# A change to a kernel

A Trainium2 kernel in raw Bass. Each change is traced through the code before it is run; then its result is given, and at the end why.

## The inputs

From the reference program:

~~~python
kernel_name = 'mk_gnn_resnorm_d2_gnn_r32_7be6f5'
~~~

The reference program's inputs, by name, type and shape:

~~~text
x: float32 [50000, 128]
src: int32 [50000]
dst: int32 [50000]
edge_attr_128: float32 [50000, 128]
L0_gnn_Wm1: float32 [256, 256]
L0_gnn_bm1: float32 [256]
L0_gnn_Wm2: float32 [256, 128]
L0_gnn_bm2: float32 [128]
L0_gnn_Wn: float32 [256, 128]
L0_gnn_bn: float32 [128]
L1_gnn_WQ: float32 [128, 128]
L1_gnn_WK: float32 [128, 128]
L1_gnn_WV: float32 [128, 128]
L1_gnn_WE: float32 [128, 128]
L1_gnn_gamma1: float32 [128]
L1_gnn_beta1: float32 [128]
L1_gnn_gamma2: float32 [128]
L1_gnn_beta2: float32 [128]
L1_gnn_W1: float32 [128, 256]
L1_gnn_b1: float32 [256]
L1_gnn_W2: float32 [256, 128]
L1_gnn_b2: float32 [128]
~~~

## The kernel

This version passes the check below. Parts that the changes do not touch are left out, as marked.

~~~python
from contextlib import ExitStack
import concourse.bass as bass
from concourse import mybir
F32 = mybir.dt.float32
I32 = mybir.dt.int32
I16 = mybir.dt.int16
ALU = mybir.AluOpType
ACT = mybir.ActivationFunctionType
AX = mybir.AxisListType
P = 128
D = 128
ROWS = 8
BLOCK = P * ROWS
HALF = BLOCK // 2
TILES = 4
GROUP = P * TILES
SPANS = (1, 2, 2, 3)
FIRST = (0, 1, 3, 5)
# ... lines 19 to 27 stand in the diff
LN_EPS = 1e-5
# ... lines 29 to 31 left out
NOT_KEPT, KEPT, KEPT_LATE = range(3)
def rows_of(table, first, n=BLOCK, rows=ROWS):
    return table[bass.ds(first, n), :].rearrange("(p r) c -> p (r c)", r=rows)
def window_of(table, base, j):
    return table[bass.ds(base, SPANS[j] * P), :].rearrange("(p c) f -> p (c f)", c=SPANS[j])
def chunks_of(j):
    return slice(FIRST[j], FIRST[j] + SPANS[j])
# ... lines 39 to 41 left out
def loop(eng, first, end):
    if end > first:
        yield first
    if end > first + 1:
        with eng.Fori(first + 1, end) as i:
            yield i
def gate(g, eng):
    eng.sem_inc(g.gates[eng.engine], 1)
class Graph:
    def __init__(self, nc, ctx, args):
# ... lines 52 to 75 left out
        self.N = self.x.shape[0]
# ... lines 77 to 90 left out
        assert self.N % ROWS == 0 and self.BLOCKS % 2 == 1 and self.BLOCKS > 2
        assert self.GROUPS == 2 * self.BLOCKS and 0 < self.TAIL_EDGES < P
        assert self.FILL_ROW < self.NP and self.N >= WINDOW
# ... lines 94 to 100 stand in the diff
        self.turned_table = dram("turned_table", (self.BLOCKS * P, BLOCK))
        self.offset_table = dram("offset_table", (self.EP,))
        self.near_table = dram("near_table", (self.EP,), I16)
        self.base_table = dram("base_table", (self.GROUPS * TILES,), I32)
        def sb(name, shape, dt=F32):
            return ctx.enter_context(nc.sbuf_tensor(name, shape, dt))
# ... lines 107 to 126 left out
        self.bases = sb("bases", [1, self.GROUPS * TILES], I32)
        self.windowed = sb("windowed", [1, 1], I32)
        self.window_row = sb("window_row", [P, CHUNKS])
        self.window_col = sb("window_col", [P, CHUNKS, P])
        self.earlier = sb("earlier", [P, P])
# ... lines 132 to 134 left out
def setup(g):
    nc = g.nc
    G = g.GROUPS
    with ExitStack() as ctx:
        def sb(name, shape, dt=F32):
            return ctx.enter_context(nc.sbuf_tensor(name, shape, dt))
        sems = []
        def sem(name):
            sems.append(nc.alloc_semaphore(name))
            return sems[-1]
# ... lines 145 to 149 left out
        ones = sb("ones", [P, P])
        edge_rows = sb("edge_rows", [P, 2, GROUP], I32)
        edge_rows_f = sb("edge_rows_f", [P, 2, GROUP])
        base_rows = sb("base_rows", [P, TILES])
        base_rows_i = sb("base_rows_i", [P, TILES], I32)
        offsets = sb("offsets", [P, GROUP])
        near_offsets = sb("near_offsets", [P, GROUP], I16)
        beyond = sb("beyond", [P, GROUP])
# ... lines 158 to 166 stand in the diff
        ps_offsets = ctx.enter_context(nc.psum_tensor("ps_offsets", [P, TILES, P], F32))
        ps_misses = ctx.enter_context(nc.psum_tensor("ps_misses", [P, 1], F32))
        ps_edges = ctx.enter_context(nc.psum_tensor("ps_edges", [P, 2, TILES, P], F32))
        ps_turn = ctx.enter_context(nc.psum_tensor("ps_turn", [P, 512], F32))
        ps_fold = ctx.enter_context(nc.psum_tensor("ps_fold", [P, 512], F32))
        filled = sem("filled")
        ones_ready = sem("ones_ready")
        ident_ready = sem("ident_ready")
        ends_loaded = sem("ends_loaded")
        window_rows_made = sem("window_rows_made")
# ... lines 177 to 182 stand in the diff
        misses_ready = sem("misses_ready")
        misses_summed = sem("misses_summed")
        weights_loaded = sem("weights_loaded")
        ends_converted = sem("ends_converted")
        ends_turned = sem("ends_turned")
        dst_clipped = sem("dst_clipped")
        rows_ready = sem("rows_ready")
# ... lines 190 to 268 left out
        def _(pe):
            pe.wait_ge(ident_ready, 1)
            pe.wait_ge(ends_converted, 1)
            for k in range(2):
                for j in range(TILES):
                    last = pe.transpose(ps_edges[:, k, j, 0:G], edge_rows_f[0:G, k, j * P:(j + 1) * P],
                                        g.ident[0:G, 0:G])
            last.then_inc(ends_turned, 1)
            pe.wait_ge(offsets_ready, 1)
# ... lines 278 to 286 stand in the diff
                last = pe.transpose(ps_turn[:, m * D:(m + 1) * D], Wm2_rows[:, m, :], g.ident[:, :])
# ... lines 288 to 294 left out
        def _(dve):
# ... lines 296 to 313 left out
            for j in range(TILES):
                cols = slice(j * P, (j + 1) * P)
                dve.tensor_scalar(beyond[0:G, cols], offsets[0:G, cols], float(SPANS[j] * P - 1), None,
                                  ALU.is_gt).then_inc(misses_ready, 1)
            dve.wait_ge(misses_ready, 4)
            dve.scalar_tensor_tensor(out=outside[0:G, :], in0=offsets[0:G, :], scalar=0.0, in1=beyond[0:G, :],
                                     op0=ALU.is_lt, op1=ALU.max).then_inc(misses_ready, 1)
            dve.wait_ge(misses_ready, 5)
# ... lines 322 to 337 stand in the diff
            dve.wait_ge(ends_turned, 2)
            dve.tensor_copy(g.offset_col[:, :, :].rearrange("p g t -> p t g"), ps_offsets[:, :, 0:G])
# ... lines 340 to 346 left out
            dve.tensor_copy(by_tile[:, TILES:2 * TILES, :], clipped[:, :, :])
# ... lines 348 to 353 stand in the diff
    nc = g.nc
    with ExitStack() as ctx:
        def sb(name, shape, dt=F32):
            return ctx.enter_context(nc.sbuf_tensor(name, shape, dt))
        sems = []
        def sem(name):
            sems.append(nc.alloc_semaphore(name))
            return sems[-1]
# ... lines 362 to 364 left out
        ones = sb("ones_a", [P, P])
        spare_i = sb("spare_i", [P, TILES], I32)
        spare = sb("spare", [P, TILES])
        ps_turn = [ctx.enter_context(nc.psum_tensor(f"ps_turn_a{h}", [P, 512], F32)) for h in range(2)]
        ps_sum = [ctx.enter_context(nc.psum_tensor(f"ps_sum_a{h}", [P, 512], F32)) for h in range(2)]
# ... lines 370 to 381 left out
            def load(n, i, b, last, kept):
                sp.wait_ge(x_turned[b][1], i)
                gate(g, sp)
                if last:
                    for a, z in pieces:
                        sp.dma_start(x_in[b][a:z, :], rows_of(g.x, n * BLOCK + a * ROWS, (z - a) * ROWS)
                                     ).then_inc(x_loaded[b], 16)
                else:
                    sp.dma_start(block_of(g, kept, n, x_in[b]), rows_of(g.x, n * BLOCK)).then_inc(x_loaded[b], 16)
# ... lines 391 to 468 left out
        def sb(name, shape):
            return ctx.enter_context(nc.sbuf_tensor(f"{name}_u{k}", shape, F32))
# ... lines 471 to 474 left out
        ps_sum = [ctx.enter_context(nc.psum_tensor(f"ps_sum_u{k}{h}", [P, 512], F32)) for h in range(2)]
# ... lines 476 to 483 left out
            def load(n, i, b):
                sp.wait_ge(s["h_turned"][b][1], i + slot0[b])
                gate(g, sp)
                sp.dma_start(sums_in[b][:, :], rows_of(g.sums[k % 2], n * BLOCK)).then_inc(s["sums_loaded"][b], 16)
# ... lines 488 to 535 left out
def in_its_form(g, eng, general, windowed):
    flag = eng.value_load(g.windowed[0:1, 0:1], min_val=0, max_val=1)
    with eng.If(flag > 0):
        windowed(eng)
    with eng.Else():
        general(eng)
def gather_rows_of(g, s, pool, b, j, gathers):
    for into, table, index in gathers(b, j):
# ... lines 544 to 546 left out
def scatter_tile(g, s, pool, b, j, scatter):
    table, index, rows_in = scatter(b, j)
    pool.indirect_dma_start(out=table, out_offset=bass.IndirectOffsetOnAxis(ap=index, axis=0),
                            in_=rows_in, in_offset=None, compute_op=ALU.add).then_inc(s["scattered"][b][j], 16)
def scatter_in_turn(g, s, pool, runs, i, b, j, scatter):
    if j:
        pool.wait_ge(s["scattered"][b][j - 1], (i + runs) * 16 + 16)
    else:
# ... lines 555 to 562 stand in the diff
        for b in range(2):
            pool.wait_ge(s["numbers_ready"][b], i + runs + runs // n_pairs + 1)
            gate(g, pool)
# ... lines 566 to 575 left out
    for b in range(2):
        pool.wait_ge(s["result_ready"][b], n_pairs + runs)
        gate(g, pool)
        for j in range(TILES):
# ... lines 580 to 593 stand in the diff
    def step(i, b, with_sums):
        pool.wait_ge(s["numbers_ready"][b], i + runs + runs // n_pairs + 1)
        gate(g, pool)
        for j in range(TILES):
            gather_rows_of(g, s, pool, b, j, gathers)
        if with_sums:
            add_group(i - 2 + b, 1 - b)
# ... lines 601 to 608 left out
    add_group(n_pairs - 1, 0)
# ... lines 610 to 621 stand in the diff
    sp.wait_ge(s[used][b], i + runs)
    gate(g, sp)
    sp.dma_start(offsets[b][:, :], table[bass.ds(i * 2 * GROUP + b * GROUP, GROUP)]
                 .partition_broadcast(P)).then_inc(s["offsets_loaded"][b], 16)
def find_same(g, s, dve, runs, i, b, offsets, same):
    dve.wait_ge(s["offsets_loaded"][b], (i + runs) * 16 + 16)
    dve.wait_ge(s["result_ready"][b], i + runs)
# ... lines 629 to 632 left out
def find_target_rows(g, s, dve, runs, i, b, offsets, target_row):
    dve.wait_ge(s["offsets_loaded"][b], (i + runs) * 16 + 16)
    dve.wait_ge(s["target_rows_picked"][b], i + runs)
    for streams in ALIKE:
# ... lines 637 to 639 left out
        span, at, n = SPANS[some[0]], FIRST[some[0]], len(some)
# ... lines 641 to 649 left out
        last = dve.tensor_scalar(spread[b][:, chunks_of(j), :].rearrange("p c q -> p (c q)"),
                                 g.window_col[:, chunks_of(j), :].rearrange("p c q -> p (c q)"),
                                 g.offset_col[:, bass.ds(i * 2 + b, 1), j:j + 1].rearrange("p a t -> p (a t)"),
                                 None, ALU.is_equal)
# ... lines 654 to 659 left out
        last = dve.scalar_tensor_tensor(out=matches[:, j, :], in0=same[b][:, j, :], scalar=1.0,
                                        in1=g.earlier[:, :], op0=ALU.mult, op1=ALU.mult,
                                        accum_out=repeats[:, j:j + 1])
# ... lines 663 to 671 left out
def pass_messages(g, s, k, table, zeros=None):
    nc = g.nc
    PAIRS = g.GROUPS // 2
    runs = k * PAIRS
    with ExitStack() as ctx:
        def sb(name, shape, dt=F32):
            return ctx.enter_context(nc.sbuf_tensor(f"{name}_m{k}", shape, dt))
        def ps(name):
            return ctx.enter_context(nc.psum_tensor(f"{name}_m{k}", [P, 512], F32))
        gathered = [[sb(f"gathered{b}{e}", [P, TILES, D]) for e in range(2)] for b in range(2)]
# ... lines 682 to 688 left out
        near_offsets = [sb(f"near_offsets{b}", [P, GROUP], I16) for b in range(2)]
        same = [sb(f"same{b}", [P, TILES, P]) for b in range(2)]
        ps_turn = [ps(f"ps_turn{e}") for e in range(2)]
        ps_hidden = [ps(f"ps_hidden{m}") for m in range(2)]
        ps_msg = ps("ps_msg")
        ps_sum = [ps(f"ps_sum{u}") for u in range(2)]
# ... lines 695 to 709 stand in the diff
            def source(b, j):
                return gathered[b][0][:, j, :], table, numbers[b][:, j:j + 1]
            def target(b, j):
# ... lines 713 to 722 stand in the diff
                                               result_of, PAIRS),
                lambda eng: gather_and_add_windows(
# ... lines 725 to 728 left out
        def _(sp):
            def zero(i, b):
                if zeros is not None:
                    sp.dma_start(rows_of(g.attn_sums, i * 2 * GROUP + b * GROUP, GROUP, TILES),
                                 zeros).then_inc(s["zeros_stored"], 16)
            def general(sp):
                for i in loop(sp, 0, PAIRS):
                    for b in range(2):
# ... lines 737 to 747 stand in the diff
        @block.tensor
        def _(pe):
# ... lines 750 to 783 left out
            def general(pe):
# ... lines 785 to 793 left out
            def turn_sources(i, b):
                pe.wait_ge(s["gathered"][b], (i + runs + 1) * 16 * GATHERS)
# ... lines 796 to 802 stand in the diff
                for j in tiles:
                    to = ps_turn[1][:, j * P:(j + 1) * P]
                    if j in FETCHED:
                        mm = pe.transpose(to, gathered[b][1][:, j, :], g.ident[:, :])
                        continue
# ... lines 808 to 820 stand in the diff
                        mm = pe.matmul(ps_sum[u][:, (at + c) * D:(at + c + 1) * D], spread[b][:, FIRST[j] + c, :],
                                       messages[:, j, :], start=True, stop=True)
                mm.then_inc(s["combined"], 1)
            def windowed(pe):
                def step(i, b, last):
                    then = (i + b, 1 - b)
# ... lines 827 to 836 stand in the diff
                for i in loop(pe, 0, PAIRS - 1):
# ... lines 838 to 843 left out
        def _(act):
# ... lines 845 to 855 left out
            def copy_result(i, b):
# ... lines 857 to 861 left out
                act.wait_ge(s["combined"], (i + runs) * 2 + b + 1)
# ... lines 863 to 874 stand in the diff
                        copy_sources(i, b)
                        act.wait_ge(s["ends_turned"][1], (i + runs) * 2 + b + 1)
                        next_numbers(i, b)
                        first_hidden(i, b)
                        copy_result(i, b)
            def windowed(act):
# ... lines 881 to 884 left out
                def step(i, b, last):
                    first_hidden(i, b)
                    if not last:
                        copy_sources(i + b, 1 - b)
                        after_picks(i + b, 1 - b)
                    copy_window_sums(i, b)
# ... lines 891 to 901 left out
        def _(dve):
# ... lines 903 to 906 left out
            def copy_targets():
                if k:
                    copy = dve.tensor_scalar(turned[1][:, :], ps_turn[1][:, :], 0.0, None, ALU.max)
                else:
                    copy = dve.tensor_copy(turned[1][:, :], ps_turn[1][:, :])
                copy.then_inc(s["turn_copied"][1], 1)
            def add_bias(i, b):
                dve.wait_ge(s["messages_summed"], (i + runs) * 2 + b + 1)
# ... lines 915 to 920 stand in the diff
            def general(dve):
                for i in loop(dve, 0, PAIRS):
                    for b in range(2):
                        find_same(g, s, dve, runs, i, b, offsets, same)
                        find_rows(i, b)
                        dve.wait_ge(s["ends_turned"][1], (i + runs) * 2 + b + 1)
                        copy_targets()
                        second_hidden(i, b)
                        add_bias(i, b)
            def windowed(dve):
                def step(i, b, remain):
                    second_hidden(i, b)
                    add_bias(i, b)
# ... lines 934 to 939 stand in the diff
                        find_target_rows(g, s, dve, runs, i + 1, b, near_offsets, target_row)
                find_target_rows(g, s, dve, runs, 0, 0, near_offsets, target_row)
                find_target_rows(g, s, dve, runs, 0, 1, near_offsets, target_row)
                find_spread(g, s, dve, runs, 0, 0, spread, lambda: dve.wait_ge(s["combined"], runs * 2))
                dve.wait_ge(s["target_rows_picked"][0], runs + 1)
# ... lines 945 to 956 left out
def kept_ranges(g, late=True):
    ends = [(g.EARLY // 2, KEPT), (g.BLOCKS // 2, NOT_KEPT)]
# ... lines 959 to 964 left out
def over_early_blocks(g, eng, body, fixed=False):
# ... lines 966 to 984 left out
        last = dve.bn_stats(stats[:, r, :], total[:, r * D:(r + 1) * D])
# ... lines 986 to 989 left out
        last = dve.bn_aggr(moments[:, r, :], stats[:, r, :])
# ... lines 991 to 994 left out
        def sb(name, shape):
            return ctx.enter_context(nc.sbuf_tensor(f"{name}_f", shape, F32))
# ... lines 997 to 1009 left out
            def load(n, i, b, last, kept):
                sp.wait_ge(s["residual_added"][b], i)
                gate(g, sp)
                sp.dma_start(sums_in[b][:, :], rows_of(g.sums[0], n * BLOCK)).then_inc(s["sums_loaded"][b], 16)
                if kept:
                    return
                for a, z in pieces if last else [(0, P)]:
                    sp.dma_start(x_in[b][a:z, :], rows_of(g.x, n * BLOCK + a * ROWS, (z - a) * ROWS)
                                 ).then_inc(s["x_loaded"][b], 16)
# ... lines 1019 to 1083 left out
def attend(g, s):
    nc = g.nc
    PAIRS = g.GROUPS // 2
    with ExitStack() as ctx:
        def sb(name, shape, dt=F32):
            return ctx.enter_context(nc.sbuf_tensor(f"{name}_t", shape, dt))
        def ps(name, n=512):
            return ctx.enter_context(nc.psum_tensor(f"{name}_t", [P, n], F32))
# ... lines 1092 to 1102 left out
        clipped = sb("clipped", [P, TILES * HEADS])
# ... lines 1104 to 1118 stand in the diff
            at = sum(SPANS[k] for k in rounds[r] if k < j)
            return r, at
        ps_turn = ps("ps_turn")
        ps_target = ps("ps_target")
        ps_edge = ps("ps_edge")
# ... lines 1124 to 1129 stand in the diff
            def end(b, j, e):
                at = e * TILES + j
# ... lines 1132 to 1141 stand in the diff
                                               result_of, PAIRS),
                lambda eng: gather_and_add_windows(
# ... lines 1144 to 1146 left out
        def _(sp):
# ... lines 1148 to 1162 left out
            def load(i, b, windowed, last=False):
                if windowed:
                    load_windows(g, s, sp, 0, i, b, g.x1_table, windows)
                load_edges(i, b, last)
                if windowed:
# ... lines 1168 to 1180 stand in the diff
                for j in range(TILES):
                    mm = pe.transpose(to[:, j * P:(j + 1) * P], of[:, j, :], g.ident[:, :])
                mm.then_inc(done, 1)
            def turn_edges(i, b):
                pe.wait_ge(s["edges_loaded"][b], i * 32 + 32)
                pe.wait_ge(s["sources_copied"], i * 2 + b)
# ... lines 1187 to 1194 left out
            def pick_targets(i, b):
# ... lines 1196 to 1228 left out
            def combine(i, b):
# ... lines 1230 to 1232 left out
                for j in range(TILES):
                    at = (j % 2) * AT
                    mm = pe.matmul(ps_sum[j // 2][:, at:at + AT], same[b][:, j, :], messages[b][:, j, :],
                                   start=True, stop=True)
                mm.then_inc(s["combined"][b], 1)
            def sum_windows(i, b):
                n = i * 2 + b
                pe.wait_ge(s["values_weighted"], n + 1)
                pe.wait_ge(s["spread_ready"][b], i + 1)
                for r in range(3):
# ... lines 1243 to 1249 stand in the diff
                            mm = pe.matmul(ps_sum[r % 2][:, at:at + AT], spread[b][:, FIRST[j] + c, :],
                                           messages[b][:, j, :], start=True, stop=True)
                    mm.then_inc(s["combined"][b], 1)
            def general(pe):
                for i in loop(pe, 0, PAIRS):
                    for b in range(2):
                        turn_edges(i, b)
                        turn_sources(i, b, gathers=2 * TILES)
                        turn_targets(i, b)
                        project(i, b)
                        combine(i, b)
            def windowed(pe):
# ... lines 1262 to 1266 left out
                def step(i, b, remain):
                    if remain > 0:
                        project(*ahead(i, b, 1))
                    if remain > 1:
                        turn_group(*ahead(i, b, 2))
                    sum_windows(i, b)
# ... lines 1273 to 1282 left out
        def _(act):
# ... lines 1284 to 1292 left out
            def copy_keys_values(i, b):
                act.wait_ge(s["kv_projected"], i * 2 + b + 1)
# ... lines 1295 to 1297 left out
            def weigh(i, b, parts):
                act.wait_ge(s["clipped"], i * 2 + b + 1)
                act.wait_ge(s["combined"][b], i * parts)
# ... lines 1301 to 1313 stand in the diff
                         .rearrange("p a t -> p (a t)"))
                act.wait_ge(s["combined"][b], i + 1)
# ... lines 1316 to 1318 left out
                last.then_inc(s["result_ready"][b], 1)
            def general(act):
# ... lines 1321 to 1329 left out
            def windowed(act):
# ... lines 1331 to 1364 left out
        def _(dve):
            def copy_targets():
                dve.tensor_copy(targets_t[:, :], ps_target[:, :]).then_inc(s["targets_copied"], 1)
# ... lines 1368 to 1390 left out
            def weigh_values(i, b):
                n = i * 2 + b
                dve.wait_ge(s["weights_ready"], n + 1)
                dve.tensor_tensor(
# ... lines 1395 to 1397 left out
                    ALU.mult).then_inc(s["values_weighted"], 1)
            def general(dve):
                for i in loop(dve, 0, PAIRS):
                    for b in range(2):
                        find_same(g, s, dve, 0, i, b, offsets, same)
                        dve.wait_ge(s["targets_turned"], i * 2 + b + 1)
# ... lines 1404 to 1409 stand in the diff
                def copy_picked(i, b):
                    dve.wait_ge(s["target_rows_picked"][b], i + 1)
                    copy_targets()
                def step(i, b, remain):
                    if remain > 0:
                        spread_targets(*ahead(i, b, 1))
                        score_edges(*ahead(i, b, 1))
# ... lines 1417 to 1422 stand in the diff
                spread_targets(0, 0)
                find_target_rows(g, s, dve, 0, 0, 1, near_offsets, target_row)
# ... lines 1425 to 1442 left out
def finish_attention(g, s):
    nc = g.nc
    with ExitStack() as ctx:
        def sb(name, shape, dt=F32):
            return ctx.enter_context(nc.sbuf_tensor(f"{name}_y", shape, dt))
# ... lines 1448 to 1555 left out
        def sb(name, shape, dt=F32):
            return ctx.enter_context(nc.sbuf_tensor(f"{name}_z", shape, dt))
        def ps(name):
            return ctx.enter_context(nc.psum_tensor(f"{name}_z", [P, 512], F32))
# ... lines 1560 to 1571 left out
            def load(n, i, b, last, kept):
                if kept:
                    return
                sp.wait_ge(s["y_normed"][b], i)
                gate(g, sp)
                sp.dma_start(y_in[b][:, :], g.turned_table[bass.ds(n * P, P), :]).then_inc(s["y_loaded"][b], 16)
# ... lines 1578 to 1650 left out
        def sb(name, shape, dt=F32):
            return ctx.enter_context(nc.sbuf_tensor(f"{name}_o", shape, dt))
# ... lines 1653 to 1671 left out
            def load(n, i, b, last, kept):
                if not kept:
                    sp.wait_ge(s["z_normed"][b], i)
                    gate(g, sp)
                    sp.dma_start(z_in[b][:, :], g.turned_table[bass.ds(n * P, P), :]).then_inc(s["z_loaded"][b], 16)
                sp.wait_ge(s["residual_added"][b], i)
                gate(g, sp)
                sp.dma_start(x1_in[b][:, :], rows_of(g.x1_table, n * BLOCK)).then_inc(s["x1_loaded"][b], 16)
# ... lines 1680 to 1773 left out
def gnn_then_transformer(nc, **args):
    with ExitStack() as ctx:
# ... lines 1776 to 1791 left out
        setup(g)
# ... lines 1793 to 1799 stand in the diff
        with nc.sbuf_tensor("zeros", [P, TILES * AT], F32) as zeros:
# ... lines 1801 to 1819 left out
        finish_messages(g, sems("f", "sums_loaded x_loaded x1_stored residual_added normed",
# ... lines 1821 to 1828 stand in the diff
        g.kept_late = ctx.enter_context(nc.sbuf_tensor("kept_late", [P, g.RESIDENT - g.EARLY, BLOCK], F32))
# ... lines 1830 to 1854 left out
~~~

## The check

Each version is built for the chip and then run in the instruction-level simulator with its race detector on. The run must end, and the outputs must be finite and agree with the reference within bounds. A version can fail by a data race, a semaphore race, a deadlock, NaN or inf, wrong values, a read of memory that it has not written, or a refusal by the build. The simulator fills memory that was never written with NaN and refuses most reads of bytes that still belong to an earlier tile.

## Change 1, to the kernel above

~~~diff
--- before.py
+++ after.py
@@ -19,9 +19,14 @@
 ALIKE = ((0,), (1, 2), (3,))
 CHUNKS = sum(SPANS)
 WINDOW = P * max(SPANS)
-PICKED = (0, 1, 2, 3)
+PICKED = (0, 1, 2)
 FETCHED = tuple(j for j in range(TILES) if j not in PICKED)
 GATHERS = TILES + len(FETCHED)
+PICK_CHUNKS = sum(SPANS[j] for j in PICKED)
+RETURNED = (0, 1)
+ACCUMULATED = tuple(j for j in range(TILES) if j not in RETURNED)
+RETURN_CHUNKS = sum(SPANS[j] for j in RETURNED)
+LAG = 4
 HEADS = 8
 DH = D // HEADS
 AT = D + HEADS
@@ -94,7 +99,7 @@
         def dram(name, shape, dt=F32):
             return nc.dram_tensor(name, shape, dt)
         self.gates = {eng.engine: ctx.enter_context(nc.semaphore(f"gate{n}"))
-                      for n, eng in enumerate((nc.gpsimd, nc.sync, nc.vector))}
+                      for n, eng in enumerate((nc.gpsimd, nc.sync, nc.vector, nc.scalar))}
         self.sums = [dram(f"sums{t}", (self.NP + GROUP, D)) for t in range(2)]
         self.attn_sums = dram("attn_sums", (self.NP + GROUP, AT))
         self.x1_table = dram("x1_table", (self.NP, D))
@@ -158,9 +163,11 @@
         outside = sb("outside", [P, GROUP])
         outside_real = sb("outside_real", [P, GROUP])
         misses = sb("misses", [P, 1])
-        window_ends = sb("window_ends", [P, TILES])
-        crossed = sb("crossed", [P, TILES - 1])
-        crossings = sb("crossings", [P, 1])
+        bases_f = sb("bases_f", [1, G * TILES])
+        crossed = sb("crossed", [1, G * TILES])
+        crossings = sb("crossings", [1, TILES])
+        all_crossings = sb("all_crossings", [1, 1])
+        all_misses = sb("all_misses", [1, 1])
         window_row_i = sb("window_row_i", [P, CHUNKS], I32)
         window_col_i = sb("window_col_i", [P, CHUNKS, P], I32)
         clipped = sb("clipped", [P, TILES, G])
@@ -177,6 +184,7 @@
         bases_ready = sem("bases_ready")
         offsets_ready = sem("offsets_ready")
         near_ready = sem("near_ready")
+        order_checked = sem("order_checked")
         offsets_written = sem("offsets_written")
         bases_written = sem("bases_written")
         bases_loaded = sem("bases_loaded")
@@ -278,9 +286,8 @@
             for j in range(TILES):
                 last = pe.transpose(ps_offsets[:, j, 0:G], offsets[0:G, j * P:(j + 1) * P], g.ident[0:G, 0:G])
             last.then_inc(ends_turned, 1)
-            pe.wait_ge(misses_ready, 8)
-            pe.matmul(ps_misses[0:1, 0:1], misses[0:G, :], ones[0:G, 0:1], start=True, stop=False)
-            pe.matmul(ps_misses[0:1, 0:1], crossings[0:G, :], ones[0:G, 0:1], start=False,
+            pe.wait_ge(misses_ready, 6)
+            pe.matmul(ps_misses[0:1, 0:1], misses[0:G, :], ones[0:G, 0:1], start=True,
                       stop=True).then_inc(misses_summed, 1)
             pe.wait_ge(weights_loaded, 16 * len(loads))
             for m in range(2):
@@ -322,16 +329,6 @@
             dve.scalar_tensor_tensor(out=outside_real[0:G, :], in0=edge_rows_f[0:G, 1, :],
                                      scalar=float(g.FILL_ROW), in1=outside[0:G, :], op0=ALU.is_lt, op1=ALU.mult,
                                      accum_out=misses[0:G, :]).then_inc(misses_ready, 1)
-            for j in range(TILES):
-                ends = dve.tensor_scalar(window_ends[0:G, j:j + 1], base_rows[0:G, j:j + 1], float(SPANS[j] * P),
-                                         None, ALU.add)
-            ends.then_inc(misses_ready, 1)
-            dve.wait_ge(misses_ready, 7)
-            dve.scalar_tensor_tensor(out=crossed[0:G, :], in0=window_ends[0:G, 0:TILES - 1], scalar=1.0,
-                                     in1=base_rows[0:G, 1:TILES], op0=ALU.mult, op1=ALU.is_gt,
-                                     accum_out=crossings[0:G, :]).then_inc(misses_ready, 1)
-            dve.wait_ge(misses_summed, 1)
-            dve.tensor_scalar(g.windowed[:, :], ps_misses[0:1, 0:1], 0.0, None, ALU.is_equal)
             dve.wait_ge(window_rows_made, 2 * TILES)
             dve.tensor_copy(g.window_row[:, :], window_row_i[:, :])
             dve.tensor_copy(g.window_col[:, :, :], window_col_i[:, :, :])
@@ -348,6 +345,27 @@
             dve.wait_ge(folded, 1)
             dve.tensor_copy(g.Wm2n_sb[:, :, :], ps_fold[:, 0:2 * D].rearrange("p (a n) -> p a n", a=2))
             dve.tensor_copy(g.bm2n_all[:, :], ps_fold[:, 2 * D:3 * D]).then_inc(fold_copied, 1)
+            dve.wait_ge(bases_loaded, 16)
+            dve.tensor_copy(bases_f[:, :], g.bases[:, :]).then_inc(order_checked, 1)
+            dve.wait_ge(order_checked, 1)
+            tiles = bases_f[:, :].rearrange("p (g t) -> p g t", t=TILES)
+            spots = crossed[:, :].rearrange("p (g t) -> p g t", t=TILES)
+            for j in range(TILES - 1):
+                dve.scalar_tensor_tensor(out=spots[:, LAG:G, j], in0=tiles[:, LAG:G, j],
+                                         scalar=float(SPANS[j] * P), in1=tiles[:, 0:G - LAG, j + 1], op0=ALU.add,
+                                         op1=ALU.is_gt, accum_out=crossings[:, j:j + 1]).then_inc(order_checked, 1)
+            dve.wait_ge(order_checked, 1 + TILES - 1)
+            dve.scalar_tensor_tensor(out=crossed[:, 0:(G - 1) * TILES], in0=bases_f[:, 0:(G - 1) * TILES], scalar=0.0,
+                                     in1=bases_f[:, TILES:G * TILES], op0=ALU.add, op1=ALU.is_gt,
+                                     accum_out=crossings[:, TILES - 1:TILES]).then_inc(order_checked, 1)
+            dve.wait_ge(order_checked, 5)
+            dve.tensor_reduce(all_crossings[:, :], crossings[:, :], AX.X, ALU.add).then_inc(order_checked, 1)
+            dve.wait_ge(order_checked, 6)
+            dve.wait_ge(misses_summed, 1)
+            dve.tensor_tensor(all_misses[:, :], ps_misses[0:1, 0:1], all_crossings[:, :],
+                              ALU.add).then_inc(order_checked, 1)
+            dve.wait_ge(order_checked, 7)
+            dve.tensor_scalar(g.windowed[:, :], all_misses[:, :], 0.0, None, ALU.is_equal)
     nc.clear_and_free_semaphores(sems)
     nc.all_engine_barrier()
 def start_sums(g):
@@ -555,8 +573,8 @@
         pool.wait_ge(s["scattered"][1 - b][TILES - 1], (i + runs + b) * 16)
     gate(g, pool)
     scatter_tile(g, s, pool, b, j, scatter)
-def wait_for_scatters(s, eng, b, groups):
-    for j in range(TILES):
+def wait_for_scatters(s, eng, b, groups, streams=range(TILES)):
+    for j in streams:
         eng.wait_ge(s["scattered"][b][j], 16 * groups)
 def gather_and_scatter(g, s, pool, runs, gathers, scatter, n_pairs):
     def step(i, with_scatter):
@@ -580,14 +598,15 @@
             scatter_in_turn(g, s, pool, runs, n_pairs - 1, b, j, scatter)
     for b in range(2):
         wait_for_scatters(s, pool, b, n_pairs + runs)
+def load_base(g, eng, i, b, j):
+    return eng.value_load(g.bases[0:1, bass.ds(i * 2 * TILES + b * TILES + j, 1)], min_val=0, max_val=g.N - WINDOW)
 def gather_and_add_windows(g, s, pool, runs, gathers, window, n_pairs):
     def add_group(i, b):
-        bases = [pool.value_load(g.bases[0:1, bass.ds(i * 2 * TILES + b * TILES + j, 1)], min_val=0,
-                                 max_val=g.N - WINDOW) for j in range(TILES)]
+        bases = {j: load_base(g, pool, i, b, j) for j in ACCUMULATED}
         pool.wait_ge(s["result_ready"][b], i + runs + 1)
-        wait_for_scatters(s, pool, 1 - b, i + runs + b)
+        wait_for_scatters(s, pool, 1 - b, i + runs + b, ACCUMULATED)
         gate(g, pool)
-        for j in range(TILES):
+        for j in ACCUMULATED:
             table, rows_in = window(b, j)
             pool.dma_start(window_of(table, bases[j], j), rows_in, accum_op=ALU.add
                            ).then_inc(s["scattered"][b][j], 16)
@@ -610,12 +629,24 @@
     add_group(n_pairs - 1, 1)
     for b in range(2):
         wait_for_scatters(s, pool, b, n_pairs + runs)
+def load_bands(g, s, sp, runs, i, b, table, bands):
+    bases = {j: load_base(g, sp, i, b, j) for j in RETURNED}
+    wait_for_scatters(s, sp, 1 - b, i + runs + b, RETURNED)
+    gate(g, sp)
+    for j in RETURNED:
+        sp.dma_start(bands[b][:, chunks_of(j), :].rearrange("p c f -> p (c f)"), window_of(table, bases[j], j)
+                     ).then_inc(s["bands_loaded"][b], 16)
+def return_bands(g, s, act, runs, i, b, bases, window):
+    act.wait_ge(s["bands_added"][b], i + runs + 1)
+    gate(g, act)
+    for j in RETURNED:
+        table, rows_in = window(b, j)
+        act.dma_start(window_of(table, bases[j], j), rows_in).then_inc(s["scattered"][b][j], 16)
 def load_windows(g, s, sp, runs, i, b, table, windows):
     sp.wait_ge(s["target_rows_picked"][b], i + runs)
     gate(g, sp)
     for j in PICKED:
-        base = sp.value_load(g.bases[0:1, bass.ds(i * 2 * TILES + b * TILES + j, 1)], min_val=0,
-                             max_val=g.N - WINDOW)
+        base = load_base(g, sp, i, b, j)
         sp.dma_start(windows[b][:, chunks_of(j), :].rearrange("p c f -> p (c f)"), window_of(table, base, j)
                      ).then_inc(s["windows_loaded"][b], 16)
 def load_offsets(g, s, sp, runs, i, b, table, offsets, used):
@@ -695,15 +726,21 @@
         matches = sb("matches", [P, TILES, P])
         repeats = sb("repeats", [P, TILES])
         moved = sb("moved", [P, TILES])
-        windows = [sb(f"windows{b}", [P, CHUNKS, D]) for b in range(2)]
-        target_row = [sb(f"target_row{b}", [P, CHUNKS, P]) for b in range(2)]
+        windows = [sb(f"windows{b}", [P, PICK_CHUNKS, D]) for b in range(2)]
+        target_row = [sb(f"target_row{b}", [P, PICK_CHUNKS, P]) for b in range(2)]
         spread = [sb(f"spread{b}", [P, CHUNKS, P]) for b in range(2)]
         window_sums = [sb(f"window_sums{b}", [P, CHUNKS, D]) for b in range(2)]
+        bands = [sb(f"bands{b}", [P, RETURN_CHUNKS, D]) for b in range(2)]
         halves = ((0, 3), (1, 2))
         def place_of(j):
             u = 0 if j in halves[0] else 1
             at = 0 if j == halves[u][0] else SPANS[halves[u][0]]
             return u, at
+        def chunks_in_sums(j):
+            u, at = place_of(j)
+            return slice(4 * u + at, 4 * u + at + SPANS[j])
+        def window_result_of(b, j):
+            return g.sums[k % 2], window_sums[b][:, chunks_in_sums(j), :].rearrange("p c f -> p (c f)")
         block = ctx.enter_context(nc.Block())
         @block.gpsimd
         def _(pool):
@@ -713,10 +750,6 @@
                 return gathered[b][1][:, j, :], table, numbers[b][:, TILES + j:TILES + j + 1]
             def result_of(b, j):
                 return g.sums[k % 2][:, :], targets_to[b][:, j:j + 1], result[b][:, j, :]
-            def window_result_of(b, j):
-                u, at = place_of(j)
-                return g.sums[k % 2], window_sums[b][:, 4 * u + at:4 * u + at + SPANS[j], :].rearrange(
-                    "p c f -> p (c f)")
             in_its_form(
                 g, pool,
                 lambda eng: gather_and_scatter(g, s, eng, runs, lambda b, j: [source(b, j), target(b, j)],
@@ -737,11 +770,19 @@
                         load_offsets(g, s, sp, runs, i, b, g.offset_table, offsets, "same_ready")
                         zero(i, b)
             def windowed(sp):
-                for i in loop(sp, 0, PAIRS):
-                    for b in range(2):
-                        load_offsets(g, s, sp, runs, i, b, g.near_table, near_offsets, "target_rows_found")
-                        load_windows(g, s, sp, runs, i, b, table, windows)
-                        zero(i, b)
+                def step(i, b, with_bands):
+                    load_offsets(g, s, sp, runs, i, b, g.near_table, near_offsets, "target_rows_found")
+                    load_windows(g, s, sp, runs, i, b, table, windows)
+                    zero(i, b)
+                    if with_bands:
+                        load_bands(g, s, sp, runs, i - 1, b, g.sums[k % 2], bands)
+                step(0, 0, False)
+                step(0, 1, False)
+                for i in loop(sp, 1, PAIRS):
+                    step(i, 0, True)
+                    step(i, 1, True)
+                load_bands(g, s, sp, runs, PAIRS - 1, 0, g.sums[k % 2], bands)
+                load_bands(g, s, sp, runs, PAIRS - 1, 1, g.sums[k % 2], bands)
             in_its_form(g, sp, general, windowed)
             if zeros is not None:
                 sp.wait_ge(s["zeros_stored"], 48 + 16 * g.GROUPS)
@@ -796,7 +837,7 @@
                 pe.wait_ge(s["turn_copied"][0], (i + runs) * 2 + b)
                 turn(b, 0, s["ends_turned"][0])
             def pick_targets(i, b, tiles):
-                if tiles[0] == 0:
+                if 0 in tiles:
                     pe.wait_ge(s["turn_copied"][1], (i + runs) * 2 + b)
                     pe.wait_ge(s["target_rows_found"][b], i + runs + 1)
                     pe.wait_ge(s["windows_loaded"][b], (i + runs + 1) * 16 * len(PICKED))
@@ -808,13 +849,14 @@
                     for c in range(SPANS[j]):
                         mm = pe.matmul(to, windows[b][:, FIRST[j] + c, :], target_row[b][:, FIRST[j] + c, :],
                                        start=(c == 0), stop=(c == SPANS[j] - 1))
-                if tiles[-1] == TILES - 1:
+                if 2 in tiles:
                     mm.then_inc(s["target_rows_picked"][b], 1)
             def sum_windows(i, b):
                 n = (i + runs) * 2 + b
                 pe.wait_ge(s["messages_ready"], n + 1)
                 pe.wait_ge(s["spread_ready"][b], i + runs + 1)
                 pe.wait_ge(s["result_ready"][1 - b], i + runs + b)
+                pe.wait_ge(s["bands_added"][1 - b], i + runs + b)
                 for j in halves[0] + halves[1]:
                     u, at = place_of(j)
                     for c in range(SPANS[j]):
@@ -827,10 +869,10 @@
                     first_layer(i, b)
                     if not last:
                         turn_sources(*then)
-                        pick_targets(*then, [0, 1])
+                        pick_targets(*then, [0, 1, 3])
                     second_layer(i, b)
                     if not last:
-                        pick_targets(*then, [2, 3])
+                        pick_targets(*then, [2])
                     sum_windows(i, b)
                 turn_sources(0, 0)
                 pick_targets(0, 0, [0, 1, 2, 3])
@@ -863,12 +905,15 @@
                 act.copy(result[b][:, :, :].rearrange("p j c -> p (j c)"),
                          ps_sum[0][:, :]).then_inc(s["result_ready"][b], 1)
             def copy_window_sums(i, b):
-                wait_for_scatters(s, act, b, i + runs)
+                bases = {j: load_base(g, act, i, b, j) for j in RETURNED}
+                wait_for_scatters(s, act, b, i + runs, ACCUMULATED)
                 act.wait_ge(s["combined"], (i + runs) * 2 + b + 1)
-                for u in range(2):
-                    last = act.copy(window_sums[b][:, 4 * u:4 * u + 4, :].rearrange("p c f -> p (c f)"),
-                                    ps_sum[u][:, :])
+                for j in ACCUMULATED:
+                    u, at = place_of(j)
+                    last = act.copy(window_sums[b][:, chunks_in_sums(j), :].rearrange("p c f -> p (c f)"),
+                                    ps_sum[u][:, at * D:(at + SPANS[j]) * D])
                 last.then_inc(s["result_ready"][b], 1)
+                return_bands(g, s, act, runs, i, b, bases, window_result_of)
             def general(act):
                 for i in loop(act, 0, PAIRS):
                     for b in range(2):
@@ -915,6 +960,15 @@
                 dve.tensor_tensor(messages[:, :, :], ps_msg[:, :].rearrange("p (j c) -> p j c", c=D),
                                   g.bm2n_all[:, :].unsqueeze(1).broadcast_to([P, TILES, D]),
                                   ALU.add).then_inc(s["messages_ready"], 1)
+            def add_bands(i, b):
+                dve.wait_ge(s["bands_loaded"][b], (i + runs + 1) * 16 * len(RETURNED))
+                dve.wait_ge(s["combined"], (i + runs) * 2 + b + 1)
+                for j in RETURNED:
+                    u, at = place_of(j)
+                    last = dve.tensor_tensor(window_sums[b][:, chunks_in_sums(j), :].rearrange("p c f -> p (c f)"),
+                                             ps_sum[u][:, at * D:(at + SPANS[j]) * D],
+                                             bands[b][:, chunks_of(j), :].rearrange("p c f -> p (c f)"), ALU.add)
+                last.then_inc(s["bands_added"][b], 1)
             def find_rows(i, b):
                 if k == 0:
                     find_scatter_rows(g, s, dve, i, b, same, matches, repeats, moved)
@@ -934,6 +988,8 @@
                     if remain > 0:
                         dve.wait_ge(s["target_rows_picked"][1 - b], i + b + runs + 1)
                         copy_targets()
+                    add_bands(i, b)
+                    if remain > 0:
                         find_spread(g, s, dve, runs, i + b, 1 - b, spread,
                                     lambda: dve.wait_ge(s["combined"], (i + runs) * 2 + b))
                     if remain > 1:
@@ -1104,15 +1160,16 @@
         messages = [sb(f"messages{b}", [P, TILES, AT]) for b in range(2)]
         unused = sb("unused", [P, 1])
         near_offsets = [sb(f"near_offsets{b}", [P, GROUP], I16) for b in range(2)]
-        windows = [sb(f"windows{b}", [P, CHUNKS, D]) for b in range(2)]
-        target_row = [sb(f"target_row{b}", [P, CHUNKS, P]) for b in range(2)]
+        windows = [sb(f"windows{b}", [P, PICK_CHUNKS, D]) for b in range(2)]
+        target_row = [sb(f"target_row{b}", [P, PICK_CHUNKS, P]) for b in range(2)]
         spread = [sb(f"spread{b}", [P, CHUNKS, P]) for b in range(2)]
         window_sums = [sb(f"window_sums{b}", [P, CHUNKS, AT]) for b in range(2)]
-        gathered = [[sb(f"gathered{b}0", [P, TILES, D]), windows[b][:, 0:TILES, :]] for b in range(2)]
+        bands = [sb(f"bands{b}", [P, RETURN_CHUNKS, AT]) for b in range(2)]
+        gathered = [[sb(f"gathered{b}{e}", [P, TILES, D]) for e in range(2)] for b in range(2)]
         offsets = [target_row[b][:, 0:TILES, :].rearrange("p j q -> p (j q)") for b in range(2)]
         same = [spread[b][:, 0:TILES, :] for b in range(2)]
         result = [window_sums[b][:, 0:TILES, :] for b in range(2)]
-        rounds = ((3,), (0, 1), (2,))
+        rounds = (RETURNED, (3,), (2,))
         round_at = (0, 3, 6)
         def place_of(j):
             r = [j in streams for streams in rounds].index(True)
@@ -1124,6 +1181,10 @@
         ps_query = ps("ps_query")
         ps_kv = ps("ps_kv", 1024)
         ps_sum = [ps(f"ps_sum{u}") for u in range(2)]
+        def window_result_of(b, j):
+            r, at = place_of(j)
+            at += round_at[r]
+            return g.attn_sums, window_sums[b][:, at:at + SPANS[j], :].rearrange("p c f -> p (c f)")
         block = ctx.enter_context(nc.Block())
         @block.gpsimd
         def _(pool):
@@ -1132,10 +1193,6 @@
                 return gathered[b][e][:, j, :], g.x1_table[:, :], numbers[b][:, at:at + 1]
             def result_of(b, j):
                 return g.attn_sums[:, :], targets_to[b][:, j:j + 1], result[b][:, j, :]
-            def window_result_of(b, j):
-                r, at = place_of(j)
-                at += round_at[r]
-                return g.attn_sums, window_sums[b][:, at:at + SPANS[j], :].rearrange("p c f -> p (c f)")
             in_its_form(
                 g, pool,
                 lambda eng: gather_and_scatter(g, s, eng, 0, lambda b, j: [end(b, j, 0), end(b, j, 1)],
@@ -1168,13 +1225,26 @@
                     load_offsets(g, s, sp, 0, i, b, g.near_table, near_offsets, "target_rows_found")
                 else:
                     load_offsets(g, s, sp, 0, i, b, g.offset_table, offsets, "same_ready")
-            def over_pairs(windowed):
+            def general(sp):
                 for i in loop(sp, 0, PAIRS - 1):
-                    load(i, 0, windowed)
-                    load(i, 1, windowed)
-                load(PAIRS - 1, 0, windowed, last=True)
-                load(PAIRS - 1, 1, windowed, last=True)
-            in_its_form(g, sp, lambda _: over_pairs(False), lambda _: over_pairs(True))
+                    load(i, 0, False)
+                    load(i, 1, False)
+                load(PAIRS - 1, 0, False, last=True)
+                load(PAIRS - 1, 1, False, last=True)
+            def windowed(sp):
+                def step(i, b, last=False):
+                    load(i, b, True, last)
+                    load_bands(g, s, sp, 0, i - 1, b, g.attn_sums, bands)
+                load(0, 0, True)
+                load(0, 1, True)
+                for i in loop(sp, 1, PAIRS - 1):
+                    step(i, 0)
+                    step(i, 1)
+                step(PAIRS - 1, 0, last=True)
+                step(PAIRS - 1, 1, last=True)
+                load_bands(g, s, sp, 0, PAIRS - 1, 0, g.attn_sums, bands)
+                load_bands(g, s, sp, 0, PAIRS - 1, 1, g.attn_sums, bands)
+            in_its_form(g, sp, general, windowed)
         @block.tensor
         def _(pe):
             def turn(to, of, done):
@@ -1243,7 +1313,7 @@
                     if r == 0:
                         pe.wait_ge(s["result_ready"][1 - b], i + b)
                     if r == 2:
-                        pe.wait_ge(s["part_copied"], 2 * n + 1)
+                        pe.wait_ge(s["bands_added"][b], i + 1)
                     for j in rounds[r]:
                         for c in range(SPANS[j]):
                             at = (place_of(j)[1] + c) * AT
@@ -1301,13 +1371,15 @@
                 act.activation(messages[b][:, :, D:AT], clipped[:, :].rearrange("p (j h) -> p j h", h=HEADS),
                                ACT.Exp).then_inc(s["weights_ready"], 1)
             def copy_window_sums(i, b):
-                wait_for_scatters(s, act, b, i)
-                for r in range(3):
+                bases = {j: load_base(g, act, i, b, j) for j in RETURNED}
+                wait_for_scatters(s, act, b, i, ACCUMULATED)
+                for r in (1, 2):
                     act.wait_ge(s["combined"][b], 3 * i + r + 1)
                     cols = sum(SPANS[j] for j in rounds[r])
-                    copied = s["part_copied"] if r < 2 else s["result_ready"][b]
-                    act.copy(window_sums[b][:, round_at[r]:round_at[r] + cols, :].rearrange("p c f -> p (c f)"),
-                             ps_sum[r % 2][:, 0:cols * AT]).then_inc(copied, 1)
+                    last = act.copy(window_sums[b][:, round_at[r]:round_at[r] + cols, :].rearrange("p c f -> p (c f)"),
+                                    ps_sum[r % 2][:, 0:cols * AT])
+                last.then_inc(s["result_ready"][b], 1)
+                return_bands(g, s, act, 0, i, b, bases, window_result_of)
             def copy_result(i, b):
                 wait_for_scatters(s, act, b, i)
                 act.copy(targets_to[b][:, :], g.scatter_rows[:, bass.ds(i * 2 + b, 1), :]
@@ -1404,6 +1476,13 @@
                         copy_targets()
                         score_edges(i, b)
                         weigh_values(i, b)
+            def add_bands(i, b):
+                dve.wait_ge(s["bands_loaded"][b], (i + 1) * 16 * len(RETURNED))
+                dve.wait_ge(s["combined"][b], 3 * i + 1)
+                dve.tensor_tensor(window_sums[b][:, 0:RETURN_CHUNKS, :].rearrange("p c f -> p (c f)"),
+                                  ps_sum[0][:, 0:RETURN_CHUNKS * AT],
+                                  bands[b][:, :, :].rearrange("p c f -> p (c f)"),
+                                  ALU.add).then_inc(s["bands_added"][b], 1)
             def windowed(dve):
                 def spread_targets(i, b):
                     find_spread(g, s, dve, 0, i, b, spread, lambda: dve.wait_ge(s["combined"][b], 3 * i))
@@ -1417,6 +1496,7 @@
                         weigh_values(*ahead(i, b, 1))
                     if remain > 1:
                         copy_picked(*ahead(i, b, 2))
+                    add_bands(i, b)
                     if remain > 2:
                         find_target_rows(g, s, dve, 0, *ahead(i, b, 3), near_offsets, target_row)
                 find_target_rows(g, s, dve, 0, 0, 0, near_offsets, target_row)
@@ -1793,7 +1873,7 @@
         start_sums(g)
         messages = sems("m", "gathered numbers_ready result_ready same_ready offsets_loaded turn_copied "
                              "ends_turned hidden_ready hidden_summed windows_loaded target_rows_found "
-                             "target_rows_picked spread_ready",
+                             "target_rows_picked spread_ready bands_loaded bands_added",
                         "messages_ready messages_summed combined zeros_made zeros_stored "
                         "repeats_counted rows_moved rows_found", tiles="scattered")
         nodes = sems("u", "sums_loaded h_copied sum_ready h_projected sums_stored", quads="h_turned")
@@ -1821,8 +1901,8 @@
                                 "row_stats row_moments rooted inverted shifts_ready"))
         attend(g, sems("t", "gathered numbers_ready result_ready same_ready offsets_loaded edges_loaded "
                             "windows_loaded target_rows_found target_rows_picked edges_turned "
-                            "combined spread_ready",
-                       "part_copied edges_copied sources_turned sources_copied targets_turned targets_copied kv_projected "
+                            "combined spread_ready bands_loaded bands_added",
+                       "edges_copied sources_turned sources_copied targets_turned targets_copied kv_projected "
                        "kv_copied queries_projected multiplied edges_projected edges_used scored scaled clipped weights_ready "
                        "values_weighted table_loaded", tiles="scattered"))
         clear()
~~~

### Trace

1. Hunks in order.
- Constants: PICKED drops stream 3, so FETCHED=(3,), GATHERS=5, PICK_CHUNKS=5. RETURNED=(0,1), ACCUMULATED=(2,3), RETURN_CHUNKS=3, LAG=4.
- Gates gain `nc.scalar`.
- Setup: the crossing test moves to DVE's end, over `bases_f` on one partition; `order_checked` is new; PE's `misses_ready` wait falls from 8 to 6.
- Helpers: `wait_for_scatters` takes streams; `load_base`, `load_bands`, `return_bands` are new; Pool adds only streams 2 and 3.
- Message pass: `bands` appear, `windows` and `target_row` shrink, SP loads bands, PE picks in another order and waits on `bands_added`, ACT copies streams 2 and 3, DVE adds streams 0 and 1.
- Attention: the same scheme with rounds ((0,1),(3,),(2,)); `gathered[b][1]` gets its own memory; `part_copied` goes.
- Semaphore lists follow.

2. Setup counts. `misses_ready` gets 4 from `beyond`, then 5, then 6 from `outside_real`; PE waits 6, so the count closes. `order_checked` goes 1 (copy), 2 to 4 (three streams), 5 (order over groups), 6 (reduce), 7 (sum); the waits are 1, `1 + TILES - 1`=4, 5, 6, 7. `crossed` is rewritten only after 4. `bases_f` is read after 1, and `crossings` column 3 is written before 5. `ps_misses` is read after `misses_summed`, with one PSUM input beside one SBUF input, which VectorE may take. Whoever writes `ones`, and which wait orders PE after it, stands in left-out lines.

3. Does the order test make unordered DRAM windows disjoint? It requires end_j(g) <= base_{j+1}(g-4) for g>=4 and bases that never fall. For g=3, end_j(3) <= end_j(4) <= base_{j+1}(0), so early groups are covered. A pair that can overlap is stream 1 at group n with stream 2 at n-5 or older. `load_bands` of n waits on the return of n-1, whose issue on ACT follows `wait_for_scatters(s, act, b, i + runs, ACCUMULATED)`, meaning group n-3 is done. So n-5 has landed.

4. Read-modify-write of streams 0 and 1. SP waits `scattered[1-b]` >= 16*(i+runs+b): group 0 needs 0, group 1 needs 16 on b=0, group 2 needs 16 on b=1. Each is the previous group's full store, so the load sees it. For the last group, (PAIRS-1, 1), the value is 16*(PAIRS+runs) on b=0. The same-stream chain is ordered.

5. Buffer reuse. Is `bands[b]` overwritten while DVE reads group n-2? SP's load of n follows the store of n-1, which ACT issued after `bands_added` of n-1; DVE increments that after n-2's add. Is `window_sums[b]` of streams 0 and 1 rewritten by DVE while the store of n-2 reads it? `bands_loaded` of n lies behind SP's load of n-1, which waited for the store of n-2. `scattered` counts 16 per DMA, and `bands_loaded` is awaited in 32s, which is two DMAs. Neither mixes increments of two groups in flight.

6. Deadlock, messages, middle group n. DVE: add n, then spread n+1, then rows n+2. SP step n+2: offsets (needs rows found n), windows (needs picks n), bands n (needs store n-1). PE picks n+1 before summing n; its `bands_added` wait asks for n-1. ACT's return of n waits for add n, which needs `combined` n and bands n; neither needs later ACT work. Group 0 starts with zero counts, and the last two bands are loaded after the loop. No cycle shows.

7. Attention chain. DVE's `copy_picked` of n+2 needs windows n+2, which SP issues before bands n. PE's r==2 waits `bands_added` n; the add needs only `3 * i + 1`, round 0. No cycle. Bank 0 is read by DVE in round 0, rewritten in round 2 after that add, then read by ACT after `3i+3`; the next round 0 waits `result_ready`. Bank 1 is ACT's alone. Here the two readers are ordered.

8. Picks. `[0, 1, 3]` then `[2]`: the wait runs at `0 in tiles`, the increment at `2 in tiles`; in the opening `[0, 1, 2, 3]` the last instruction is the transpose of stream 3, so the increment is on the last. `windows` reaches chunk FIRST[2]+2=5=PICK_CHUNKS. `offsets` and `same` views need 4 chunks and have 5 and 8. `gathered[b][1]` for stream 3 is filled by Pool, awaited through `16 * GATHERS`. The lambda that lists gathers, and `after_picks`, are left out. Space: messages lose 6144 and gain 3072 bytes; attention changes by -6144+3264+4096=+1216 bytes, against a total that cannot be formed.

9. Who reads `ps_sum` in the message pass? `halves = ((0, 3), (1, 2))` puts streams 0 and 3 in bank `ps_sum[0]`, 1 and 2 in `ps_sum[1]`. ACT's new loop is `for j in ACCUMULATED`: stream 2 from bank 1, then stream 3 from bank 0. DVE's `add_bands` reads stream 0 from bank 0, then stream 1 from bank 1. All 128 partitions, so every quadrant is shared.

10. Is there an edge between those readers? ACT waits `scattered` of ACCUMULATED and `combined` n+1. DVE waits `bands_loaded` and the same `combined` n+1. For group 0 the scatter wait is met at once when runs=0, and bands 0 may already be loaded, so both may start on one increment. `bands_loaded` n depends on the store of n-1, not on ACT's copies of n. `return_bands` makes ACT wait for DVE only after the copies; DVE never waits for `result_ready` n here. So ACT's read of stream 3 and DVE's add on stream 0 in bank 0 are unordered, as are streams 2 and 1 in bank 1.

11. Does a pair of reads count? The Trainium skill's PSUM page says ScalarE and VectorE reading one bank and quadrant at once raise PSUM_COLLISION even at disjoint columns, reads against reads included, and return wrong data. Before the change ACT alone read these banks in windowed form. Group 0's chain and the banks' small copies of several hundred elements make overlap plausible, whenever `g.windowed` is 1; otherwise the general form hides it. Whether the detector treats two reads as a conflict is not shown.

12. Weighing. DRAM order, semaphores, buffer reuse and the queue chain close. The fault left is the shared message-pass banks, unordered between ACT and DVE, which attention avoids by its rounds. The forecast is a PSUM bank conflict in the first message pass, with real doubt over whether read against read is reported; if it is not, a pass is likely, the riskiest access then being the SP band load, closed by its `wait_for_scatters`.

Verdict before the run: it fails with a data race (chance of passing: 47 in 100).

### Result

The version failed with a data race.

~~~text
PsumBankConflict: PSUM bank conflict (core 0): Activation READ(ps_sum1_m0) and the earlier DVE READ(ps_sum1_m0) both use PSUM bank 6, partitions 0-31, and nothing orders them: the earlier instruction is DVE instruction #149 and engine Activation is only synchronized with DVE instructions through #146.
Prior Instruction I-3622 : DVE TensorTensor out=[dt.float32@window_sums0_m0_set+512:[[1024, 128], [1, 256]]] in=[dt.float32@ps_sum1_m0_set:[[512, 128], [1, 256]], dt.float32@bands0_m0_set+128:[[384, 128], [1, 256]]] op=AluOpType.add  update:S[m_bands_added0]++1
Current Instruction I-3206 : ACT TensorCopy wait:S[m_combined]>=1 out=[dt.float32@window_sums0_m0_set+768:[[1024, 128], [1, 256]]] in=[dt.float32@ps_sum1_m0_set+256:[[512, 128], [1, 256]]] 
~~~

## Trying a fix

Steps 9 and 10 found this: Activation's copy of stream 2 and DVE's add of stream 1 (#149, known only through #146) share `ps_sum1_m0`, bank 6. Streams 3 and 0 share `ps_sum0_m0` likewise. ACT must wait for `bands_added` before both copies, since no two-bank split separates the owners.

~~~diff
--- before.py
+++ after.py
@@ -909,4 +909,5 @@
                 wait_for_scatters(s, act, b, i + runs, ACCUMULATED)
                 act.wait_ge(s["combined"], (i + runs) * 2 + b + 1)
+                act.wait_ge(s["bands_added"][b], i + runs + 1)
                 for j in ACCUMULATED:
                     u, at = place_of(j)
~~~

The wait puts both ACT copies after both DVE adds of the same group, and the next group's adds follow PE's wait on `result_ready`. `return_bands` already waited for that count directly afterwards, and the add needs nothing from this group's `result_ready`, so no new cycle should arise. No space or increment changes. What remains is a second fault hidden behind the early stop, likeliest in attention or in the DRAM bands; a pass is more likely than not. Chance of passing: 80 in 100.

The patched version passed the check.

The pass confirms that one added wait on `bands_added` removes the reported conflict, and that no other fault then shows in the check; the patched version was not run on a chip. The patch cures the fault in both banks. It gives up the overlap of ACT's copies with DVE's adds: streams 2 and 3 now also wait for the bands of streams 0 and 1, and so does Pool through `result_ready`. In the message pass the same wait in `return_bands` is now redundant. The try's "must" is too strong: DVE's adds waiting for this group's `result_ready` would order the same reads the other way (not run).

## Why change 1 failed

The deciding rule: two engines that read one PSUM bank in the same 32-partition quadrant need an order between them, even at disjoint columns. The message reports such a pair of reads. The Trainium skill's PSUM page agrees: ScalarE and VectorE reads overlapping in one bank and quadrant raise `PSUM_COLLISION` and mostly return wrong data, so a chip is exposed whenever they coincide (not run). Before the change ACT alone read these banks in windowed form.

The trace in hindsight. Steps 9 and 10 decided it, and both hold: they list the readers of each bank and find no edge between them. The byte changes of step 8 recount: messages -6144 and +3072, attention +1216. The result settles the doubt in steps 11 and 12, that the detector might pass two reads: it reports them. Step 2's order of `ones` before PE and step 8's gather list and `after_picks` rested on left-out lines. The attention pass, which step 7 found ordered, is untouched by the patch, and the patched version passes with it.

To carry over. When a change moves part of a PSUM evacuation from one engine to another, list the bank of every tile each engine reads or writes. Two engines that use one bank and quadrant, reads against reads included, need an order between them, or separate banks or quadrants, even at disjoint columns.
